# A change to a kernel

A Trainium2 kernel in Tile. Each change is traced through the code before it is run; then its result is given, and at the end why.

## The kernel

This version passes the check below. Parts that the changes do not touch are left out, as marked.

~~~python
from contextlib import ExitStack
import concourse.bass as bass
import concourse.tile as tile
from concourse import mybir
from concourse._compat import with_exitstack
F32 = mybir.dt.float32
BF = mybir.dt.bfloat16
I32 = mybir.dt.int32
AF = mybir.ActivationFunctionType
ALU = mybir.AluOpType
AX = mybir.AxisListType
PSUM = bass.MemoryType.PSUM
# ... lines 13 to 18 left out
FAR = 1e30
@with_exitstack
def general_path(ctx: ExitStack, tc: tile.TileContext, x, src, dst, edge_attr,
                              edge_weight, Wq, bq, Wk, bk, Wv, bv, Wo, bo, lam, out):
    nc = tc.nc
    N, F = x.shape
    E = src.shape[0]
    P = 128
# ... lines 27 to 40 left out
    consts = ctx.enter_context(tc.tile_pool(name="consts", bufs=1))
    dram = ctx.enter_context(tc.tile_pool(name="dram", bufs=1, space=DRAM))
    q_table = dram.tile([NH * P, F], F32, name="q_table")
# ... lines 44 to 46 left out
    nc.gpsimd.iota(jp, pattern=[[1, P]], base=0, channel_multiplier=-1)
    ident = consts.tile([P, P], F32, name="ident")
    nc.vector.tensor_scalar(ident, jp, 0.0, None, op0=ALU.is_equal)
# ... lines 50 to 52 left out
    nc.vector.tensor_scalar(ident_hi, ident, float(P), None, op0=ALU.mult)
# ... lines 54 to 58 left out
    nc.gpsimd.iota(slots, pattern=[[1, P]], base=0, channel_multiplier=0,
                   allow_small_or_imprecise_dtypes=True)
# ... lines 61 to 67 left out
    end = consts.tile([P, NH], F32, name="end")
# ... lines 69 to 72 left out
    for lo in range(0, NH, NPART):
        hi = min(lo + NPART, NH - 1)
# ... lines 75 to 89 left out
        for w, to in ((Wq, wqv[:, 0, :]), (Wv, wqv[:, 1, :]), (Wk, wk), (Wo, wo)):
            w_in = wload.tile([P, F], F32, name="w_in")
# ... lines 92 to 99 left out
    src_i = edges.tile([P, J + 1], I32, name="src_i")
    dst_i = edges.tile([P, J + 1], I32, name="dst_i")
    att = edges.tile([P, J + 1], F32, name="att")
    dst_f = edges.tile([P, J + 1], F32, name="dst_f")
    lo_b = edges.tile([P, J + 1], BF, name="lo_b")
    hi_b = edges.tile([P, J + 1], BF, name="hi_b")
    with tc.tile_pool(name="prep", bufs=1) as prep:
        nc.vector.memset(dst_i[:, J:], 0)
        per_edge(dst, dst_i)
        part = prep.tile([P, J + 1], I32, name="part")
# ... lines 110 to 112 left out
        part = prep.tile([P, J + 1], I32, name="part2")
        nc.vector.tensor_single_scalar(part, dst_i, 7, op=ALU.logical_shift_right)
        nc.vector.tensor_copy(hi_b, part)
        per_edge(src, src_i)
        weight = prep.tile([P, J + 1], F32, name="weight")
        nc.vector.memset(weight[:, J:], 1.0)
        per_edge(edge_weight.rearrange("e o -> (e o)"), weight)
        lam_sb = prep.tile([P, 1], F32, name="lam_sb")
        nc.sync.dma_start(lam_sb, lam[None, :].to_broadcast([P, 1]))
        nc.gpsimd.tensor_tensor(att, weight, lam_sb.to_broadcast([P, J + 1]), op=ALU.pow)
        blank = prep.tile([P, C * R], F32, name="blank")
# ... lines 124 to 135 left out
    with tc.tile_pool(name="node", bufs=2) as node, \
# ... lines 137 to 139 left out
        for lo in range(0, NH, NPART):
            mean = node.tile([P, NPART, 2], F32, name="mean")
            inv = node.tile([P, NPART, 1], F32, name="inv")
            for i in range(NPART):
                stats = node.tile([P, 6], F32, name="stats", bufs=4)
# ... lines 145 to 153 left out
                h_ps = node_ps.tile([P, P], F32, name="h_ps")
# ... lines 155 to 172 left out
        upto = hist.tile([P, NH], F32, name="upto", bufs=1)
        nc.vector.tensor_tensor_scan(upto, degree, zeros, 0.0, op0=ALU.add, op1=ALU.add)
        before_ps = hist_ps.tile([P, 1], F32, name="before_ps")
        nc.tensor.matmul(before_ps, later, upto[:, NH - 1:NH], start=True, stop=True)
        before = hist.tile([P, 1], F32, name="before", bufs=1)
        nc.vector.tensor_copy(before, before_ps)
        nc.vector.tensor_scalar(end, upto, before, None, op0=ALU.add)
# ... lines 180 to 192 left out
    with tc.tile_pool(name="work", bufs=3) as work, \
            tc.tile_pool(name="tables", bufs=3) as tables, \
            tc.tile_pool(name="edge_ps", bufs=1, space=PSUM) as edge_ps:
# ... lines 196 to 203 left out
            qq = work.tile([P, B, 2, F], F32, name="qq", bufs=4)
# ... lines 205 to 225 left out
            at = work.tile([P, 2, B], F32, name="at")
# ... lines 227 to 270 left out
    W = 512
    NB = W // P
    lists = ordered.rearrange("(g s e c) r -> s e g (c r)", g=4, s=NS, e=P)
    kept = states.rearrange("(g s e c) r -> s e g c r", g=4, s=NS, e=P)
    with tc.tile_pool(name="scan", bufs=2) as scan, \
            tc.tile_pool(name="scan_ps", bufs=2, space=PSUM) as scan_ps, \
            tc.tile_pool(name="back_ps", bufs=2, space=PSUM) as back_ps:
# ... lines 278 to 283 left out
                weight = scan.tile([P, NB, 4 * R], F32, name="weight")
# ... lines 285 to 308 left out
                far = scan.tile([P, W], F32, name="far")
# ... lines 310 to 314 left out
                keep = scan.tile([P, W], F32, name="keep")
# ... lines 316 to 331 left out
                    t_ps = back_ps.tile([P, NB, 4, R], F32, name="t_ps")
# ... lines 333 to 338 left out
    with tc.tile_pool(name="ends", bufs=1) as ends, \
            tc.tile_pool(name="fin", bufs=2) as fin, \
            tc.tile_pool(name="fin_ps", bufs=2, space=PSUM) as fin_ps:
# ... lines 342 to 344 left out
        some = ends.tile([P, NH], F32, name="some")
        nc.vector.tensor_scalar(some, degree, 0.0, None, op0=ALU.is_gt)
# ... lines 347 to 355 left out
        rows = to_rows(ends, spot, [P, 4, NH], "rows")
        for lo in range(0, NH, NFIN):
            st = fin.tile([P, NFIN, 4, 3 * R], F32, name="st", bufs=3)
# ... lines 359 to 364 left out
            top = fin.tile([P, NFIN, LOG], F32, name="top")
# ... lines 366 to 399 left out
            for i in range(0, NFIN, B):
                nb = min(B, NFIN - i)
                h_ps = fin_ps.tile([P, B, P], F32, name="h_ps")
# ... lines 403 to 415 left out
            hi = min(lo + NFIN, NH - 1)
# ... lines 417 to 420 left out
def ordered_path(ctx: ExitStack, tc: tile.TileContext, flag, x, src, dst, edge_attr, edge_weight,
                 Wq, bq, Wk, bk, Wv, bv, Wo, bo, lam, out):
    nc = tc.nc
    N, F = x.shape
    E = src.shape[0]
    P = 128
    NI = -(-N // P)
    NP = P * NI
    BE, JN = 512, 4
    NB = -(-E // BE)
    S = 5
    T = (NB + S - 1) // S
    G = T - 1
    RB = 4
    RW = NB // RB
    RC = RB * BE
    EL = E - (NB - 1) * BE
    assert S * G + 1 == NB and NB % RB == 0 and EL % JN == 0
    W = 38
    K3 = 3 * W
    H3 = 3 * HEADS
    R = S * H3
    HEAD = 64
    NU, CU = NI // 2, 7
    CH = 2 * CU
    UN = 2 * P
# ... lines 447 to 452 stand in the diff
                and (s == S - 1 or UN * u <= START * (s + 1) + NEAR)]
    def stored_at(u):
        of = parts_of(u)
        t = -(-(UN * (u + 1) + NEAR - START * of[0]) // RATE)
        return t + 2 if len(of) == 1 and t < T else None
    dram = ctx.enter_context(tc.tile_pool(name="dram", bufs=1, space=DRAM))
# ... lines 459 to 464 stand in the diff
    jp = consts.tile([P, P], I32, name="jp")
    nc.gpsimd.iota(jp, pattern=[[1, P]], base=0, channel_multiplier=-1)
    ident = consts.tile([P, P], F32, name="ident")
    nc.vector.tensor_scalar(ident, jp, 0.0, None, op0=ALU.is_equal)
# ... lines 469 to 474 stand in the diff
    before = consts.tile([P, 1], F32, name="before")
    nc.vector.tensor_scalar(before, third, -1.0, None, op0=ALU.mult)
    ones3 = consts.tile([3, P], BF, name="ones3")
    nc.vector.memset(ones3, 1.0)
    eps = consts.tile([P, 1], F32, name="eps")
    nc.vector.memset(eps, EPS)
    wq, wv, wk, wo = [consts.tile([P, F], F32, name=n) for n in ("wq", "wv", "wk", "wo")]
    b3 = consts.tile([3, 3, F], BF, name="b3")
    bv3, bk3, bo3 = [b3[:, i, None, :].to_broadcast([3, JN, F]) for i in range(3)]
    bq_all = consts.tile([P, F], F32, name="bq_all")
# ... lines 485 to 491 stand in the diff
    shows = consts.tile([K4, JN, S, W], BF, name="shows")
# ... lines 493 to 500 stand in the diff
    load = edges.enter_context(tc.tile_pool(name="load", bufs=2))
    pinned = {}
    def pin(inst):
        engine = str(inst.ins.engine)
        if engine in pinned:
            tc.add_manual_dep(inst.ins, pinned[engine], mybir.DependencyInfo(
                mybir.DependencyClass.NoSync, mybir.DependencyReason.DATA), reason="in order")
        pinned[engine] = inst.ins.name
        return inst
    def rows_in(to, t, q):
        top, cut = (RW - 1) * RC, 96
        pin(q.dma_start(to[0:cut, :], t[:cut * RC].rearrange("(r c) -> r c", c=RC)))
        pin(q.dma_start(to[cut:RW - 1, :], t[cut * RC:top].rearrange("(r c) -> r c", c=RC)))
        pin(q.dma_start(to[RW - 1:RW, :E - top], t[None, top:E]))
    qqs, st, eas, behind, base_v, places = {}, {}, {}, {}, {}, {}
    def block_rows(t):
        lo = t if t < G else t - 1
        return lo, slice(0, S * G) if t < G else slice(1, S * G + 1)
    def fetch(t):
        if t >= T:
            return
        far = load.tile([R, BE + 1], BF, name="far", bufs=4)
        lo = t * BE
# ... lines 524 to 530 stand in the diff
        if t >= G:
            return
        at, part = block_rows(t)
        relb = places[t] = load.tile([P, S, BE], BF, name="relb")
        pin(nc.sync.dma_start(relb, rel_d[part].rearrange("(s b) e -> s b e", b=G)
                              [None, :, at, :].to_broadcast([P, S, BE])))
    def fetch_rows(t, of=range(S)):
        if t >= G:
            return
# ... lines 540 to 547 stand in the diff
            pin(nc.sync.dma_start(
                ea, edge_attr[:end * BE, :].rearrange("(s b p j) f -> p s b (j f)", s=S, b=G, p=P)
                [:, :, t, :]))
# ... lines 551 to 561 stand in the diff
                        reason="close behind the products")
            qqs[g] = qq
    few = {}
    def fetch_few():
        few["i"] = consts.tile([EL, 2], I32, name="few_i")
        for i, t in enumerate((src, dst)):
            pin(nc.sync.dma_start(few["i"][:, i:i + 1], t[end * BE:, None]))
    def gather_few():
        rows = gath.tile([P, JN, F], F32, name="qq")[:EL]
        few["q"], few["ea"] = rows[:, 0:2, :], rows[:, 2, :]
        pin(nc.sync.dma_start(few["ea"], edge_attr[end * BE:, :]))
        for i in range(2):
            pin(nc.gpsimd.indirect_dma_start(
                out=few["q"][:, i, :], out_offset=None, in_=q_table,
                in_offset=bass.IndirectOffsetOnAxis(ap=few["i"][:, i:i + 1], axis=0)))
    def units(t, lo, n, c):
        return t[lo * 2 * P:(lo + n) * 2 * P, :].rearrange("(u p k) c -> p u (k c)", p=P, k=2)
    def nodes_in(to, lo, n, q):
        to = to.rearrange("p (u k) f -> p u (k f)", k=2)
        full = min(lo + n, NU - 1) - lo
        if full < n:
            nc.gpsimd.memset(to[96:, full:, :], 0.0)
            pin(q.dma_start(to[:LAST, full, :],
                            x[(NU - 1) * 2 * P:, :].rearrange("(p k) f -> p (k f)", k=2)))
        pin(q.dma_start(to[:, :full, :], units(x, lo, full, F)))
    with tc.tile_pool(name="prep", bufs=1) as prep, \
# ... lines 588 to 691 stand in the diff
            pin(nc.scalar.copy(to, w_ps))
        def turn_ws():
# ... lines 694 to 700 stand in the diff
            pin(nc.vector.tensor_copy(terms[:, 1], rest))
# ... lines 702 to 713 stand in the diff
            pin(nc.vector.tensor_add(sq, stats[:, :, 2], stats[:, :, 5]))
# ... lines 715 to 740 stand in the diff
            n = len(tiles_of(g))
            q_ps = node_ps.tile([P, JN, F], F32, name="q_ps")
# ... lines 743 to 841 stand in the diff
        if u < NU - 1:
            pin(nc.sync.dma_start(to, units(x, u, 1, F)[:, 0, :]))
        else:
            pin(nc.vector.memset(to[96:, :], 0.0))
            pin(nc.sync.dma_start(to[:LAST, :],
                                  x[u * UN:, :].rearrange("(p k) f -> p (k f)", k=2)))
# ... lines 848 to 855 left out
    class Nodes:
# ... lines 857 to 860 left out
        def load_x(self, to=None):
# ... lines 862 to 864 left out
        def load_sums(self, to=None, more=None):
            self.ab = fin.tile([P, JN, 2, 2 * H3], F32, name="ab", bufs=3) if to is None else to
            for i, u in enumerate(self.of):
                both = slice(2 * i, 2 * i + 2)
                of = parts_of(u)
                def rows(s):
# ... lines 871 to 874 left out
        def normalize(self, lo, hi):
            if lo == 0 and self.h is None:
                self.h = fin.tile([P, JN, F], F32, name="h", bufs=4)
            for b in range(lo, min(hi, self.n)):
                n = 2 * self.of[b // 2] + b % 2
                pin(nc.scalar.activation(self.h[:, b, :], self.x[:, b, :], AF.Relu,
                                         bias=shift[:, n:n + 1], scale=inv[:, n:n + 1]))
# ... lines 882 to 928 left out
    rest = [u for _, u in todo] + [u for u in range(NU) if stored_at(u) is None]
    rest = [Nodes(rest[i:i + 2]) for i in range(0, len(rest), 2)]
    with tc.tile_pool(name="work", bufs=2) as work, \
            tc.tile_pool(name="scan", bufs=2) as scan, \
            tc.tile_pool(name="ps", bufs=1, space=PSUM) as ps:
# ... lines 934 to 987 left out
        for i in range(2):
            ends_t.append(scan.tile([K4, P], BF, name=f"ends_t{i + 2}", bufs=1))
            nc.vector.memset(ends_t[-1][0:1, :], 1.0)
        def small(shape, name):
            return ps.tile(shape, F32, name=name, tag="small", bufs=3)
# ... lines 993 to 1024 left out
        def scan_on(t):
# ... lines 1026 to 1028 left out
            pin(nc.vector.tensor_tensor_scan(u[:, :n], d["far"][:, :n], d["l"] if t < G else l_end,
                                             last.get("u", -FAR), op0=ALU.add, op1=ALU.max))
            last["u"] = u[:, BE - 1:]
            if t > 0:
                head = st[t - 1]["head"] = scan.tile([R, HEAD], F32, name="head")
                pin(nc.vector.tensor_tensor_scan(head[:, ::-1], d["far"][:, HEAD:0:-1],
                                                 u[:, HEAD - 1::-1], -FAR, op0=ALU.add, op1=ALU.max))
        def spread_far(t):
            far_ps = st[t]["far_ps"] = small([R, BE], "far_ps")
            pin(nc.scalar.copy(far_ps, st[t]["far"][:, 1:]))
        def scan_back(t):
            d = st[t]
            if t < G:
                m = d["m"] = scan.tile([R, BE], F32, name="m")
                far = d["far"][:, BE:0:-1] if "far_ps" not in d else d["far_ps"][:, ::-1]
                pin(nc.vector.tensor_tensor_scan(m[:, ::-1], far, d["u"][:, ::-1],
                                                 d["head"][:, 0:1], op0=ALU.add, op1=ALU.max))
            else:
# ... lines 1047 to 1052 stand in the diff
            m_ps = d["mT"] = small([P, JN, R], "m_ps")
            for j in range(JN):
                pin(nc.tensor.transpose(m_ps[:n, j, :], d["m"][:, j:width:JN], ident[:R, :R]))
        def powers(t):
            d = st[t]
            back = d["back"] = work.tile([P, JN, S, 2, H3], F32, name="back")
            mT = d["mT"].rearrange("p j (s c) -> p j s c", s=S)
            if t < G:
                e = back[:, :, :, 0, :]
                pin(nc.vector.tensor_sub(e, lTs[t], mT))
                pin(nc.scalar.activation(e, e, AF.Exp, scale=SCALE))
# ... lines 1064 to 1067 left out
        def weigh_powers(t):
            at, part = block_rows(t)
# ... lines 1070 to 1074 left out
        def select(t):
            at, part = block_rows(t)
# ... lines 1077 to 1089 left out
        def to_rows(t):
# ... lines 1091 to 1099 left out
            rows = work.tile([3 * W, 2, 3, 2 * H3], F32, name="rows")
            pin(nc.scalar.copy(rows, w_ps))
            d["rows"] = rows
        def put_rows(t, of=range(S)):
            for i, (lo, own) in enumerate(trios):
                for k in own:
# ... lines 1106 to 1108 left out
                    first = 1 if t == 0 and s > 0 else 0
                    upto = 1 if t == T - 1 and s < S - 1 else W
# ... lines 1111 to 1118 left out
        def nodes_before(t, s):
            new, old = pairs.get(t - t % 2), pairs.get(t - t % 2 - 2)
# ... lines 1121 to 1124 left out
        def nodes_between(t, s):
            new, old = pairs.get(t - t % 2), pairs.get(t - t % 2 - 2)
# ... lines 1127 to 1149 left out
        def halves(n=2):
            return [gath.tile([P, JN, F], F32, name="qq") for _ in range(n)]
        def begin_rest(at):
            if at in turned:
                late.update(zip(turned[at], halves(len(turned[at]))))
            for r, (of, begin) in enumerate(zip(rest, starts)):
                if at == begin:
                    to, of.h = halves()
                    of.load_x(to)
                if at == begin + 2:
                    of.normalize(0, 4)
# ... lines 1161 to 1167 stand in the diff
                        more = gath.tile([P, JN, F], F32, name="qq").rearrange("p j f -> p (j f)")
                        of.more = more[:, :of.n * 4 * H3].rearrange(
                            "p (k i c) -> p k i c", k=of.n, i=2)
                        pin(nc.gpsimd.memset(of.more, 0.0))
        banks = []
        def hold(of, apart=False):
            if apart:
                of.held = ps.tile([P, JN, F], F32, name="eT_ps", bufs=1)
            else:
                of.held = banks.pop(0)
            of.product(of.held, bv3, wv)
# ... lines 1179 to 1193 left out
        for g in range(end):
# ... lines 1195 to 1231 left out
                fetch_rows(ahead, [k])
            later(put_rows, t - 2 if s == 4 else t - 3, [(s + 1) % S])
            if t == G - 1:
                if 0 < s < 4:
                    select(G - 3 + s)
                elif s == 4:
                    for i in (G - 2, G - 1, G):
# ... lines 1239 to 1245 stand in the diff
                    sums[g][of[0] * UN:(of[0] + len(of)) * UN].rearrange(
                        "(n p) i c -> p n (i c)", p=P),
                    blank[:, None, :].to_broadcast([P, 2 * len(of), 2 * 2 * H3])))
        leaving, last_pair = pairs[G - 3], pairs[G - 1]
        leaving.store()
        put_rows(G - 3, range(1, S))
        turn_logits(G - 1)
        last_pair.scores()
        last_pair.turn(small([P, JN, P], "node_ps"))
        scan_on(G - 1)
        hold(rest[0], True)
# ... lines 1257 to 1273 left out
        for r, of in enumerate(rest):
# ... lines 1275 to 1286 left out
        for r, of in enumerate(rest):
            if of.more is not None:
                some = ends_ab[:, r * JN:r * JN + of.n]
# ... lines 1290 to 1292 left out
        for r, of in enumerate(rest):
# ... lines 1294 to 1304 left out
def kernel_body(ctx: ExitStack, tc: tile.TileContext, x, src, dst, edge_attr,
# ... lines 1306 to 1308 left out
    flags = ctx.enter_context(tc.tile_pool(name="flags", bufs=1))
    flag = flags.tile([1, 1], I32, name="flag")
    ordered_path(tc, flag, *given)
    other = nc.values_load(flag[0:1, 0:1], min_val=0, max_val=1)
# ... lines 1313 to 1316 left out
_OUTS = [((12500, 128), 'float32')]
def kernel(**inputs):
# ... lines 1319 to 1325 left out
    for name in _INS:
        a = _np.ascontiguousarray(inputs[name])
        arrays[f"in_{name}_dram"] = a
        args.append(nc.dram_tensor(f"in_{name}_dram", a.shape, _mybir.dt.from_np(a.dtype), kind="ExternalInput").ap())
    for i, (shape, dtype) in enumerate(_OUTS):
        dt = _mybir.dt.from_np(_np.dtype(dtype))
        args.append(nc.dram_tensor(f"out_{i}_dram", shape, dt, kind="ExternalOutput").ap())
# ... lines 1333 to 1335 left out
    got = tuple(r.results[0][f"out_{i}_dram"] for i in range(len(_OUTS)))
    return got[0]
~~~

## The check

Each version is built for the chip and then run in the instruction-level simulator with its race detector on. The run must end, and the outputs must be finite and agree with the reference within bounds. A version can fail by a data race, a semaphore race, a deadlock, NaN or inf, wrong values, a read of memory that it has not written, or a refusal by the build. The simulator fills memory that was never written with NaN and refuses most reads of bytes that still belong to an earlier tile. Tile gives a tile its slot at its first write; tiles of one tag take their slots in the order in which the code first writes them, while other ready work may be reordered; a deadlock over slots is found when the kernel is built.

## Change 1, to the kernel above

~~~diff
--- before.py
+++ after.py
@@ -447,6 +447,7 @@
     LAST = N // 2 - (NU - 1) * P
     assert NI % 2 == 0 and NU % CU == 0 and N % 2 == 0 and 96 <= LAST < P
     START, RATE, NEAR = round(G * BE * N / E), BE * N // E, 90
+    PACE, CLOSE = BE * N / E, 60
     def parts_of(u):
         return [s for s in range(S)
                 if (s == 0 or START * s - NEAR < UN * (u + 1))
@@ -459,6 +460,7 @@
     q_table = dram.tile([NP, F], F32, name="q_table")
     q3_table = dram.tile([3 * NP, F], BF, name="q3_table")
     rel_d = dram.tile([NB, BE], BF, name="rel_d")
+    base_d = dram.tile([NB], I32, name="base_d")
     far_d = dram.tile([NB * BE + JN], BF, name="far_d")
     sums = [dram.tile([NP, 2, 2 * H3], F32, name=f"sums{i}") for i in range(S)]
     consts = ctx.enter_context(tc.tile_pool(name="consts", bufs=1))
@@ -469,6 +471,9 @@
     third = consts.tile([P, 1], F32, name="third")
     threes = consts.tile([P, W], F32, name="threes")
     nc.gpsimd.iota(threes, pattern=[[3, W]], base=0, channel_multiplier=-1,
+                   allow_small_or_imprecise_dtypes=True)
+    blocks = consts.tile([RW, RB], F32, name="blocks")
+    nc.gpsimd.iota(blocks, pattern=[[1, RB]], base=0, channel_multiplier=RB,
                    allow_small_or_imprecise_dtypes=True)
     nc.vector.tensor_scalar(threes, threes, 0.0, None, op0=ALU.is_le)
     nc.vector.tensor_reduce(third, threes, AX.X, ALU.add)
@@ -485,7 +490,6 @@
     inv = consts.tile([P, NI], F32, name="inv")
     shift = consts.tile([P, NI], F32, name="shift")
     blank = jp.bitcast(F32)[:, :2 * 2 * H3]
-    nc.vector.memset(blank, 0.0)
     src_i = consts.tile([P, NB, JN], I32, name="src_i")
     att_t = consts.tile([P, NB, JN], F32, name="att_t")
     K4 = 1 + S * JN
@@ -493,8 +497,12 @@
     ends_t = [consts.tile([K4, P], BF, name=f"ends_t{i}") for i in range(2)]
     for to in ends_t:
         nc.vector.memset(to[0:1, :], 1.0)
-    bases = consts.tile([1, T, S], I32, name="bases")
-    LOOK, QQ = 12, 19
+    bases = consts.tile([1, NB], I32, name="bases")
+    marks = consts.tile([RW, 4, RB], F32, name="marks")
+    worst = consts.tile([RW, 1], F32, name="worst")
+    LEAD, RAW = 3, 13
+    raw_i = consts.tile([P, LEAD, S, JN], I32, name="raw_i")
+    LOOK, QQ, BEGIN = 20, 22, 12
     end = S * G
     edges = ctx.enter_context(ExitStack())
     gath = edges.enter_context(tc.tile_pool(name="gath", bufs=QQ))
@@ -524,7 +532,7 @@
         of = bass.AP(far_d.tensor, far_d.offset + lo, [[G * BE, S], [0, H3], [1, BE + 1]])
         pin(nc.sync.dma_start(far, of))
         _, base_v[t] = nc.values_load_multi_w_load_instructions(
-            bases[0:1, t, 0:S], engines=[mybir.EngineType.SP], min_val=0, max_val=N - 1,
+            bases[0:1, t:t + (S - 1) * G + 1:G], engines=[mybir.EngineType.SP], min_val=0, max_val=N - 1,
             skip_runtime_bounds_check_because="the indices of nodes are below N")
         st[t] = dict(far=far)
     def fetch_places(t):
@@ -540,8 +548,31 @@
         if 0 in of:
             st[t]["win"] = load.tile([K3, S, F], BF, name="win")
         for s in of:
-            pin(nc.sync.dma_start(st[t]["win"][:, s, :],
-                                  q3_table[bass.ds(base_v[t][s] * 3, K3), :]))
+            win = pin(nc.sync.dma_start(st[t]["win"][:, s, :],
+                                        q3_table[bass.ds(base_v[t][s] * 3, K3), :]))
+            apart(win, [term_stores[u] for u in units_of(s, t)])
+    def units_of(s, t):
+        at = PACE * (s * G + t)
+        lo, hi = at - CLOSE, at + CLOSE + W
+        return range(max(0, int(lo // UN)), min(NU - 1, int(hi // UN)) + 1)
+    term_stores = {}
+    def apart(inst, keep=()):
+        tc.declare_no_dep(inst.ins, group="terms", keep=keep,
+                          reason="rows of other nodes, as checked")
+        tc.add_to_no_dep_group("terms", inst.ins)
+    def put_terms(u, q3):
+        put = pin(nc.sync.dma_start(
+            q3_table[3 * u * UN:3 * (u + 1) * UN, :].rearrange("(p k) f -> p (k f)", k=6),
+            q3.rearrange("p k t f -> p (k t f)")))
+        apart(put)
+        term_stores[u] = put.ins
+    due_at = {}
+    for t in range(G):
+        for s in range(S):
+            for u in units_of(s, t):
+                due_at.setdefault(u, t)
+    first_units = [u for u in sorted(due_at, key=lambda u: (due_at[u], u)) if due_at[u] < 5]
+    other_units = [u for u in sorted(due_at, key=lambda u: (due_at[u], u)) if due_at[u] >= 5]
     def fetch_edges(t):
         if t < G:
             ea = eas[t] = load.tile([P, S, JN * F], F32, name="ea")
@@ -551,11 +582,12 @@
     def gather(g):
         if g < end:
             qq = gath.tile([P, JN, F], F32, name="qq")
+            s, t = g % S, g // S
             for j in range(JN):
+                at = raw_i[:, t, s, j:j + 1] if g < RAW else src_i[:, s * G + t, j:j + 1]
                 rows = pin(nc.gpsimd.indirect_dma_start(
-                    out=qq[:, j, :], out_offset=None, in_=q_table,
-                    in_offset=bass.IndirectOffsetOnAxis(
-                        ap=src_i[:, g % S * G + g // S, j:j + 1], axis=0)))
+                    out=qq[:, j, :], out_offset=None, in_=x if g < RAW else q_table,
+                    in_offset=bass.IndirectOffsetOnAxis(ap=at, axis=0)))
                 if (g - LOOK, j) in behind:
                     tc.add_manual_dep(rows.ins, behind[g - LOOK, j], mybir.DependencyInfo(
                         mybir.DependencyClass.Sync, mybir.DependencyReason.SCHED_ONLY),
@@ -588,104 +620,100 @@
             tc.tile_pool(name="node", bufs=2) as node, \
             tc.tile_pool(name="prep_ps", bufs=2, space=PSUM) as prep_ps, \
             tc.tile_pool(name="node_ps", bufs=3, space=PSUM) as node_ps:
-        lam_sb = prep.tile([RW, 1], F32, name="lam_sb")
-        pin(nc.sync.dma_start(lam_sb, lam[None, :].to_broadcast([RW, 1])))
+        raw_r = prep.tile([S, LEAD * BE], I32, name="raw_r", tag="dst")
+        pin(nc.sync.dma_start(raw_r, bass.AP(src.tensor, src.offset, [[G * BE, S], [1, LEAD * BE]])))
         w_in = prep.tile([P, 4, F], F32, name="w_in")
         pin(nc.sync.dma_start(w_in[:, 0, :], Wq))
-        src_r = prep.tile([RW, RC], I32, name="src_r", tag="step")
-        nc.gpsimd.memset(src_r[96:, :], 0)
-        weight = prep.tile([RW, RC], F32, name="weight")
-        nc.gpsimd.memset(weight[96:, :], 1.0)
-        dst_r = prep.tile([RW, RC + 2], I32, name="dst_r")
-        nc.gpsimd.memset(dst_r[96:, :], N)
-        nc.gpsimd.memset(dst_r[:, 0:1], -1)
         xq = prep.tile([P, NI, F], F32, name="xq")
         LOADS = [0, 2, 4] + list(range(CU, NU + 1, CU))
         for lo, hi in zip(LOADS, LOADS[1:]):
             nodes_in(xq[:, 2 * lo:2 * hi, :], lo, hi - lo, nc.sync)
             if lo == 0:
                 pin(nc.sync.dma_start(bq_all, bq[None, :].to_broadcast([P, F])))
-        rows_in(src_r, src, nc.sync)
-        rows_in(weight, edge_weight.rearrange("e o -> (e o)"), nc.sync)
-        rows_in(dst_r[:, 1:RC + 1], dst, nc.sync)
-        pin(nc.gpsimd.dma_start(dst_r[1:, 0:1], dst[RC - 1:(RW - 1) * RC:RC, None]))
-        pin(nc.gpsimd.dma_start(dst_r[:RW - 1, RC + 1:], dst[RC:(RW - 1) * RC + 1:RC, None]))
-        tops = prep.tile([1, T, S], I32, name="tops")
-        heads = prep.tile([1, T, S], I32, name="heads")
-        b_row = prep.tile([1, 3, F], F32, name="b_row")
-        for i, b in enumerate((bv, bk, bo)):
-            pin(nc.sync.dma_start(b_row[:, i, :], b[None, :]))
-        due = prep.tile([1, T, S], F32, name="due")
-        nc.gpsimd.iota(due, pattern=[[RATE, T], [START, S]], base=0, channel_multiplier=0,
-                       allow_small_or_imprecise_dtypes=True)
-        nc.vector.memset(bases, 0)
-        nc.vector.memset(tops, 0)
-        nc.vector.memset(heads, N)
-        for s in range(S):
-            at = s * G * BE
-            pin(nc.sync.dma_start(bases[:, :, s:s + 1], dst[None, at:at + G * BE + 1:BE, None]))
-            n = min(T, (E - at - HEAD) // BE + 1)
-            pin(nc.sync.dma_start(heads[:, :n, s:s + 1],
-                                  dst[None, at + HEAD - 1:at + (n - 1) * BE + HEAD:BE, None]))
-            n = min(T, (E - at) // BE)
-            pin(nc.sync.dma_start(tops[:, :n, s:s + 1],
-                                  dst[None, at + BE - 1:at + (n - 1) * BE + BE:BE, None]))
-        pin(nc.sync.dma_start(tops[:, T - 1:, S - 1:S], dst[None, E - 1:E, None]))
-        for i, w in enumerate((Wv, Wk, Wo)):
-            pin(nc.gpsimd.dma_start(w_in[:, i + 1, :], w))
-        lam_v = nc.values_load(lam_sb[0:1, 0:1].bitcast(I32))
-        with tc.If(lam_v != 0x3F800000):
-            nc.gpsimd.tensor_tensor(weight, weight, lam_sb.to_broadcast([RW, RC]), op=ALU.pow)
         def show():
             of = prep.tile([K4, JN, S, W], F32, name="of_f", tag="of", bufs=2)
             nc.gpsimd.iota(of, pattern=[[1, JN], [JN, S], [0, W]], base=1, channel_multiplier=-1,
                            allow_small_or_imprecise_dtypes=True)
+            row = prep.tile([1, JN, S, W], F32, name="of_row", tag="of", bufs=2)
+            nc.gpsimd.iota(row, pattern=[[0, JN], [0, S], [1, W]], base=1, channel_multiplier=0,
+                           allow_small_or_imprecise_dtypes=True)
             nc.vector.tensor_scalar(shows, of, 0.0, -1.0, op0=ALU.is_equal, op1=ALU.mult)
-            nc.gpsimd.iota(of[0:1], pattern=[[0, JN], [0, S], [1, W]], base=1, channel_multiplier=0,
-                           allow_small_or_imprecise_dtypes=True)
-            nc.vector.tensor_copy(shows[0:1], of[0:1])
+            nc.vector.tensor_copy(shows[0:1], row)
         show()
+        def raw_indices():
+            of = prep.tile([S, LEAD, P, JN], F32, name="raw_f", tag="weight")
+            for t in range(LEAD):
+                pin(nc.vector.tensor_copy(
+                    of[:, t], raw_r.rearrange("s (t p j) -> s t p j", t=LEAD, j=JN)[:, t]))
+                t_ps = prep_ps.tile([P, JN, S], F32, name="t_ps")
+                for j in range(JN):
+                    pin(nc.tensor.transpose(t_ps[:, j, :], of[:, t, :, j], ident[:S, :S]))
+                pin(nc.vector.tensor_copy(raw_i[:, t], t_ps.rearrange("p j s -> p s j")))
+        raw_indices()
+        for g in range(RAW):
+            gather(g)
+        src_r = prep.tile([RW, RC], I32, name="src_r")
+        weight = prep.tile([RW, RC], F32, name="weight", tag="weight")
+        dst_r = prep.tile([RW, RC + 1], I32, name="dst_r", tag="dst")
+        rest = E - (RW - 1) * RC
+        pin(nc.vector.memset(src_r[96:, rest:], 0))
+        pin(nc.vector.memset(weight[96:, rest:], 1.0))
+        pin(nc.vector.memset(dst_r[96:, 1 + rest:], N))
+        pin(nc.vector.memset(dst_r[:, 0:1], -1))
+        nc.vector.memset(blank, 0.0)
+        rows_in(src_r, src, nc.sync)
+        for i, w in enumerate((Wv, Wk, Wo)):
+            pin(nc.sync.dma_start(w_in[:, i + 1, :], w))
+        rows_in(dst_r[:, 1:], dst, nc.sync)
+        pin(nc.sync.dma_start(dst_r[1:, 0:1], dst[RC - 1:(RW - 1) * RC:RC, None]))
+        rows_in(weight, edge_weight.rearrange("e o -> (e o)"), nc.sync)
+        lam_sb = prep.tile([RW, 1], F32, name="lam_sb")
+        pin(nc.sync.dma_start(lam_sb, lam[None, :].to_broadcast([RW, 1])))
+        b_row = prep.tile([1, 3, F], F32, name="b_row")
+        for i, b in enumerate((bv, bk, bo)):
+            pin(nc.sync.dma_start(b_row[:, i, :], b[None, :]))
+        def powers_of_weights():
+            lam_v = nc.values_load(lam_sb[0:1, 0:1].bitcast(I32))
+            with tc.If(lam_v != 0x3F800000):
+                nc.gpsimd.tensor_tensor(weight, weight, lam_sb.to_broadcast([RW, RC]), op=ALU.pow)
         def turn_edges(of, to, which=range(RB)):
             cols = of.rearrange("r (a p j) -> r a j p", a=RB, j=JN)
             for a in which:
                 t_ps = prep_ps.tile([P, JN, RW], F32, name="t_ps")
                 for j in range(JN):
                     pin(nc.tensor.transpose(t_ps[:, j, :], cols[:, a, j, :], ident[:RW, :RW]))
-                pin(nc.vector.tensor_copy(to[:, a:NB:RB, :], t_ps.rearrange("p j r -> p r j")))
-        dst_f = dst_r.bitcast(F32)
+                pin(nc.scalar.copy(to[:, a:NB:RB, :], t_ps.rearrange("p j r -> p r j")))
         src_f = src_r.bitcast(F32)
-        rel = dst_f[:, 1:RC + 1]
-        got = {}
         def of_tile():
             return prep.tile([P, RC], BF, name="of", bufs=2)[:RW]
         def edges_0():
-            pin(nc.gpsimd.tensor_copy(src_f, src_r))
-            pin(nc.gpsimd.tensor_copy(dst_f, dst_r))
+            pin(nc.vector.tensor_copy(src_f, src_r))
         def edges_1():
             turn_edges(src_f, src_i)
-            step = got["step"] = prep.tile([RW, RC + 1], F32, name="step", tag="step")
-            pin(nc.gpsimd.tensor_sub(step, dst_f[:, 1:], dst_f[:, :RC + 1]))
         def edges_2():
             turn_edges(weight, att_t)
         def edges_3():
-            of = got["cuts"] = of_tile()
-            pin(nc.gpsimd.tensor_scalar(of, got["step"][:, :RC], 0.0, -FAR, op0=ALU.is_gt, op1=ALU.mult))
-            base_c = prep.tile([RW, RB], F32, name="base_c")
-            pin(nc.vector.tensor_copy(base_c, dst_f[:, 1:RC + 1:BE]))
+            for i, lo in enumerate((1, BE, HEAD, 0)):
+                pin(nc.vector.tensor_copy(marks[:, i], dst_r[:, lo:lo + (RB - 1) * BE + 1:BE]))
+            pin(nc.sync.dma_start(base_d.rearrange("(r a) -> r a", a=RB),
+                                  dst_r[:, 1:RC + 1:BE]))
+            rel_b = of_tile().rearrange("r (a e) -> r a e", a=RB)
             for a in range(RB):
-                part = rel[:, a * BE:(a + 1) * BE]
-                pin(nc.vector.tensor_scalar(part, part, base_c[:, a:a + 1], 1.0, op0=ALU.subtract,
-                                            op1=ALU.add))
-            rel_b = got["rel_b"] = of_tile().rearrange("r (a e) -> r a e", a=RB)
-            pin(nc.gpsimd.tensor_copy(rel_b.rearrange("r a (j p) -> r a j p", j=JN),
-                                      rel.rearrange("r (a p j) -> r a j p", a=RB, j=JN)))
+                pin(nc.vector.tensor_scalar(
+                    rel_b[:, a].rearrange("r (j p) -> r p j", j=JN),
+                    dst_r[:, 1 + a * BE:1 + (a + 1) * BE].rearrange("r (p j) -> r p j", j=JN),
+                    marks[:, 0, a:a + 1], 1.0, op0=ALU.subtract, op1=ALU.add))
+            pin(nc.sync.dma_start(rel_d.rearrange("(r a) e -> r a e", a=RB), rel_b))
+            pin(nc.sync.dma_start(bases, base_d[None, :]))
         def edges_4():
-            pin(nc.sync.dma_start(far_d[:NB * BE].rearrange("(r c) -> r c", c=RC), got["cuts"]))
-            pin(nc.sync.dma_start(far_d[None, NB * BE:], got["cuts"][0:1, 0:JN]))
-            pin(nc.sync.dma_start(rel_d.rearrange("(r a) e -> r a e", a=RB), got["rel_b"]))
-        def edges_5():
-            bad = got["bad"] = prep.tile([RW, 1], F32, name="bad")
-            pin(nc.vector.tensor_reduce(bad, got["step"][:, :RC], AX.X, ALU.min))
+            cuts = of_tile()
+            pin(nc.vector.tensor_tensor(cuts, dst_r[:, 1:], dst_r[:, :RC], op=ALU.is_gt))
+            far_b = of_tile()
+            pin(nc.scalar.mul(far_b, cuts, -FAR))
+            pin(nc.sync.dma_start(far_d[:NB * BE].rearrange("(r c) -> r c", c=RC), far_b))
+            pin(nc.sync.dma_start(far_d[None, NB * BE:], far_b[0:1, 0:JN]))
+            pin(nc.vector.scalar_tensor_tensor(cuts, dst_r[:, 1:], 0.0, dst_r[:, :RC], op0=ALU.add,
+                                               op1=ALU.is_lt, accum_out=worst))
         def turn_w(i, to):
             w_ps = prep_ps.tile([P, F], F32, name="t_ps")
             pin(nc.tensor.transpose(w_ps, w_in[:, i, :], ident))
@@ -694,7 +722,7 @@
             for i, to in ((1, wv), (2, wk), (3, wo)):
                 turn_w(i, to)
         def biases():
-            terms = prep.tile([1, 3, 3, F], BF, name="terms", tag="terms")
+            terms = prep.tile([1, 3, 3, F], BF, name="terms")
             rest = prep.tile([1, 3, F], F32, name="rest")
             pin(nc.vector.tensor_copy(terms[:, 0], b_row))
             pin(nc.vector.tensor_sub(rest, b_row, terms[:, 0]))
@@ -702,12 +730,26 @@
             pin(nc.vector.tensor_sub(terms[:, 2], rest, terms[:, 1]))
             for i in range(3):
                 pin(nc.sync.dma_start(b3[i:i + 1], terms[:, i]))
-        def statistics(lo, hi):
+        GN = -(-NI // JN)
+        NT = NI + RAW * JN
+        invs = prep.tile([P, RAW * JN], F32, name="invs")
+        shifts = prep.tile([P, RAW * JN], F32, name="shifts")
+        def tile_at(i):
+            return xq[:, i, :] if i < NI else qqs[(i - NI) // JN][:, (i - NI) % JN, :]
+        def columns(of, more, lo, hi):
+            return of[:, lo:hi] if lo < NI else more[:, lo - NI:hi - NI]
+        def count(i):
+            batch = batches[0]
+            lo, hi = batch
+            if i == lo:
+                made["stats"] = node.tile([P, CH, 6], F32, name="stats", bufs=2)
+            pin(nc.vector.bn_stats(made["stats"][:, i - lo, :], tile_at(i)))
+            if i < hi - 1:
+                return
+            batches.pop(0)
             n = hi - lo
-            stats = node.tile([P, CH, 6], F32, name="stats", bufs=1)[:, :n]
-            for i in range(n):
-                pin(nc.vector.bn_stats(stats[:, i, :], xq[:, lo + i, :]))
-            sums3 = node.tile([P, 3, CH], F32, name="sums3", bufs=4)[:, :, :n]
+            stats = made["stats"][:, :n]
+            sums3 = node.tile([P, 3, CH], F32, name="sums3", bufs=2)[:, :, :n]
             total, apart, sq = sums3[:, 0], sums3[:, 1], sums3[:, 2]
             pin(nc.vector.tensor_add(total, stats[:, :, 1], stats[:, :, 4]))
             pin(nc.vector.tensor_sub(apart, stats[:, :, 1], stats[:, :, 4]))
@@ -715,26 +757,26 @@
             pin(nc.vector.scalar_tensor_tensor(apart, apart, F / 4.0, apart, op0=ALU.mult,
                                                op1=ALU.mult))
             pin(nc.vector.tensor_add(sq, sq, apart))
-            return lo, hi, total, sq
-        def scale(lo, hi, total, sq):
-            of = inv[:, lo:hi]
+            of = columns(inv, invs, lo, hi)
             pin(nc.scalar.activation(of, sq, AF.Sqrt, bias=eps, scale=1.0 / F))
             pin(nc.vector.reciprocal(of, of))
-            pin(nc.vector.scalar_tensor_tensor(shift[:, lo:hi], total, -0.5, of, op0=ALU.mult,
-                                               op1=ALU.mult))
-        GN = -(-NI // JN)
+            pin(nc.vector.scalar_tensor_tensor(columns(shift, shifts, lo, hi), total, -0.5, of,
+                                               op0=ALU.mult, op1=ALU.mult))
         hTs = {}
         def tiles_of(g):
+            if g >= GN:
+                return range(NI + (g - GN) * JN, NI + (g - GN + 1) * JN)
             return range(g * JN, min(NI, (g + 1) * JN))
         def rectify(g):
             for i in tiles_of(g):
-                pin(nc.scalar.activation(xq[:, i, :], xq[:, i, :], AF.Relu, bias=shift[:, i:i + 1],
-                                         scale=inv[:, i:i + 1]))
+                pin(nc.scalar.activation(tile_at(i), tile_at(i), AF.Relu,
+                                         bias=columns(shift, shifts, i, i + 1),
+                                         scale=columns(inv, invs, i, i + 1)))
         def turn_h(g):
             n = len(tiles_of(g))
             h_ps = node_ps.tile([P, JN, P], F32, name="h_ps")
             for b, i in enumerate(tiles_of(g)):
-                pin(nc.tensor.transpose(h_ps[:, b, :], xq[:, i, :], ident))
+                pin(nc.tensor.transpose(h_ps[:, b, :], tile_at(i), ident))
             hT = hTs[g] = node.tile([P, JN, P], F32, name="hT", bufs=2)
             pin(nc.scalar.copy(hT[:, :n], h_ps[:, :n]))
         def nodes_q(g):
@@ -743,99 +785,67 @@
             for b in range(n):
                 pin(nc.tensor.matmul(q_ps[:, b, :], hTs[g][:, b, :], wq, start=(b == 0),
                                      stop=(b == n - 1)))
-            q = xq[:, g * JN:g * JN + n, :]
+            q = xq[:, g * JN:g * JN + n, :] if g < GN else qqs[g - GN]
             pin(nc.vector.tensor_add(q, q_ps[:, :n], bq_all[:, None, :].to_broadcast([P, n, F])))
-            pin(nc.sync.dma_start(units(q_table, g * 2, n // 2, F),
-                                  q.rearrange("p (u k) f -> p u (k f)", k=2)))
+            if g < GN:
+                pin(nc.sync.dma_start(units(q_table, g * 2, n // 2, F),
+                                      q.rearrange("p (u k) f -> p u (k f)", k=2)))
             del hTs[g]
         q3s = {}
-        def terms_q(g):
-            if g < GN:
-                n = len(tiles_of(g))
-                q = xq[:, g * JN:g * JN + n, :]
-                q3 = node.tile([P, JN, 3, F], BF, name="q3", bufs=4)
-                q3 = q3s[g] = q3[:, :n]
+        def terms_of(u, half):
+            q = xq[:, 2 * u:2 * u + 2, :]
+            if half == 0:
+                q3 = q3s[u] = node.tile([P, 2, 3, F], BF, name="q3", bufs=3)
                 pin(nc.scalar.copy(q3[:, :, 0, :], q))
                 pin(nc.vector.tensor_sub(q, q, q3[:, :, 0, :]))
-            if g > 0:
-                n = len(tiles_of(g - 1))
-                q = xq[:, (g - 1) * JN:(g - 1) * JN + n, :]
-                q3 = q3s.pop(g - 1)
+            else:
+                q3 = q3s.pop(u)
                 pin(nc.scalar.copy(q3[:, :, 1, :], q))
                 pin(nc.vector.tensor_sub(q3[:, :, 2, :], q, q3[:, :, 1, :]))
-                lo = (g - 1) * JN * P
-                pin(nc.sync.dma_start(
-                    q3_table[3 * lo:3 * (lo + n * P), :].rearrange("(u p k) f -> p u (k f)", p=P, k=6),
-                    q3.rearrange("p (u k) t f -> p u (k t f)", k=2)))
-        side = {0: edges_0, 4: turn_ws, 6: biases, 9: edges_1, 15: edges_2, 18: edges_3}
+                put_terms(u, q3)
+        side = {3: turn_ws, 8: biases, 9: edges_0, 12: edges_1, 19: powers_of_weights}
         turn_w(0, wq)
-        parts = [(2 * lo, 2 * hi) for lo, hi in zip(LOADS, LOADS[1:])]
-        measured = []
-        def measure(upto):
-            while parts and parts[0][0] < (upto + 1) * JN:
-                measured.append(statistics(*parts.pop(0)))
-        def ready(upto):
-            while measured and measured[0][0] < (upto + 1) * JN:
-                scale(*measured.pop(0))
-        measure(1)
-        ready(1)
-        for g in range(-2, GN):
-            if g + 2 < GN:
+        made = {}
+        bounds = [0, 4, 8] + list(range(20, NI, 12)) + [NI] + list(range(NI + 8, NT, 8)) + [NT]
+        batches = list(zip(bounds, bounds[1:]))
+        counted = [0]
+        def count_upto(upto):
+            while counted[0] < min(upto, NT):
+                count(counted[0])
+                counted[0] += 1
+        count_upto(8)
+        new = list(first_units)
+        for g in range(-2, GN + RAW):
+            if g + 2 < GN + RAW:
                 rectify(g + 2)
-            if 0 <= g + 1 < GN:
+            if 0 <= g + 1 < GN + RAW:
                 turn_h(g + 1)
             if g >= 0:
                 nodes_q(g)
-            ready(g + 4)
-            measure(g + 6 + min(max(g, 0), 6))
+            count_upto(8 + 4 * (g + 3))
             if g in side:
                 side[g]()
-            if g == 9:
+            if g == 10:
                 fetch_edges(0)
                 fetch_few()
-        for g in range(LOOK):
-            gather(g)
-        gather_few()
-        edges_4()
-        for g in range(GN + 1):
-            terms_q(g)
-            if g == 3:
+            r = g - GN
+            if r == -1:
+                for b in range(RAW, LOOK):
+                    gather(b)
+                gather_few()
+                edges_3()
+            if r >= 0 and r < len(new):
+                terms_of(new[r], 0)
+            if 0 < r <= len(new):
+                terms_of(new[r - 1], 1)
+            if r == 3:
+                fetch_places(0)
+            if r == 4:
+                edges_4()
                 fetch(0)
-                fetch_places(0)
-            if g == 2:
-                edges_5()
-        bad = got["bad"]
-        found = prep.tile([1, 8], F32, name="found")
-        bad_ps = prep_ps.tile([1, P], F32, name="t_ps")
-        pin(nc.tensor.transpose(bad_ps[:, :RW], bad, ident[:RW, :RW]))
-        nc.vector.tensor_reduce(found[:, 0:1], bad_ps[:, :RW], AX.X, ALU.min)
-        nc.vector.tensor_scalar(found[:, 0:1], found[:, 0:1], 0.0, None, op0=ALU.is_lt)
-        base_f = prep.tile([1, T, S], F32, name="base_f", tag="terms")
-        pin(nc.vector.tensor_copy(base_f, bases))
-        top_f = tops.bitcast(F32)
-        pin(nc.vector.tensor_copy(top_f, tops))
-        head_f = heads.bitcast(F32)
-        pin(nc.vector.tensor_copy(head_f, heads))
-        nc.vector.tensor_sub(head_f[:, 1:], head_f[:, 1:], top_f[:, :T - 1])
-        nc.vector.tensor_reduce(found[:, 6:7], head_f[:, 1:].rearrange("o t s -> o (t s)"), AX.X, ALU.min)
-        nc.vector.tensor_scalar(found[:, 6:7], found[:, 6:7], 0.5, None, op0=ALU.is_lt)
-        nc.vector.tensor_sub(top_f, top_f, base_f)
-        nc.vector.tensor_reduce(found[:, 1:2], top_f.rearrange("o t s -> o (t s)"), AX.X, ALU.max)
-        nc.vector.tensor_scalar(found[:, 1:2], found[:, 1:2], float(W) - 0.5, None, op0=ALU.is_gt)
-        halo = prep.tile([1, 8], F32, name="halo")
-        nc.vector.tensor_tensor(halo[:, 1:S], base_f[:, 0, 1:S], base_f[:, 1, 1:S], op=ALU.is_equal)
-        nc.vector.tensor_reduce(found[:, 2:3], halo[:, 1:S], AX.X, ALU.max)
-        nc.vector.tensor_sub(halo[:, 0:S - 2], base_f[:, 1, 2:S], base_f[:, 0, 1:S - 1])
-        nc.vector.tensor_scalar(halo[:, 0:S - 2], halo[:, 0:S - 2], float(W) - 0.5, None, op0=ALU.is_lt)
-        nc.vector.tensor_reduce(found[:, 3:4], halo[:, 0:S - 2], AX.X, ALU.max)
-        far = top_f
-        nc.vector.tensor_sub(far, base_f, due)
-        nc.vector.tensor_reduce(found[:, 4:5], far, AX.XY, ALU.min)
-        nc.vector.tensor_scalar(found[:, 4:5], found[:, 4:5], -float(NEAR), None, op0=ALU.is_lt)
-        nc.vector.tensor_reduce(found[:, 5:6], far[:, 0:2], AX.XY, ALU.max)
-        nc.vector.tensor_scalar(found[:, 5:6], found[:, 5:6], float(NEAR), None, op0=ALU.is_gt)
-        nc.vector.tensor_reduce(found[:, 7:8], found[:, 0:7], AX.X, ALU.max)
-        nc.vector.tensor_copy(flag, found[:, 7:8])
+            if r == 6:
+                edges_2()
+        assert len(new) < RAW
     fin = ctx.enter_context(tc.tile_pool(name="fin", bufs=2))
     def unit_in(to, u):
         to = to.rearrange("p k f -> p (k f)")
@@ -1047,6 +1057,59 @@
                 head = st[t - 1]["head"]
                 m = d["m"] = scan.tile([R, HEAD], F32, name="m_end", bufs=1)
                 pin(nc.vector.tensor_sub(m, head, l_end))
+        held = {}
+        def other_terms(t, s):
+            if s == 0 and other_units and due_at[other_units[0]] <= t + 5:
+                held["u"] = other_units.pop(0)
+            if not held:
+                return
+            u = held["u"]
+            if s == 0:
+                held["q"] = work.tile([P, 2, F], F32, name="more_q", bufs=1)
+                pin(nc.sync.dma_start(held["q"].rearrange("p k f -> p (k f)"),
+                                      units(q_table, u, 1, F)[:, 0, :]))
+            elif s == 2:
+                q3 = held["q3"] = work.tile([P, 2, 3, F], BF, name="more_q3", bufs=1)
+                pin(nc.scalar.copy(q3[:, :, 0, :], held["q"]))
+                pin(nc.vector.tensor_sub(held["q"], held["q"], q3[:, :, 0, :]))
+            elif s == 3:
+                pin(nc.scalar.copy(held["q3"][:, :, 1, :], held["q"]))
+                pin(nc.vector.tensor_sub(held["q3"][:, :, 2, :], held["q"], held["q3"][:, :, 1, :]))
+                put_terms(u, held["q3"])
+                held.clear()
+        def examine():
+            n = 5
+            seen = scan.tile([RW, n, RB], F32, name="seen", bufs=1)
+            base, top, first, prev = [marks[:, i] for i in range(4)]
+            pin(nc.vector.tensor_sub(seen[:, 0], top, base))
+            pin(nc.vector.tensor_scalar(seen[:, 0], seen[:, 0], float(W) - 0.5, None, op0=ALU.is_gt))
+            pin(nc.vector.tensor_sub(seen[:, 1], first, prev))
+            pin(nc.vector.tensor_scalar(seen[:, 1], seen[:, 1], 0.5, None, op0=ALU.is_lt))
+            pin(nc.vector.scalar_tensor_tensor(seen[:, 4], blocks, -PACE, base, op0=ALU.mult,
+                                               op1=ALU.add))
+            pin(nc.vector.tensor_scalar(seen[:, 2], seen[:, 4], CLOSE - 1.0, None, op0=ALU.is_gt))
+            pin(nc.vector.tensor_scalar(seen[:, 3], seen[:, 4], 1.0 - CLOSE, None, op0=ALU.is_lt))
+            pin(nc.vector.tensor_scalar(seen[:, 4], worst.to_broadcast([RW, RB]), 0.5, None,
+                                        op0=ALU.is_gt))
+            some = scan.tile([RW, 1], F32, name="some", bufs=1)
+            pin(nc.vector.tensor_reduce(some, seen.rearrange("r i a -> r (i a)"), AX.X, ALU.max))
+            some_ps = small([1, RW], "some_ps")
+            pin(nc.tensor.transpose(some_ps, some, ident[:RW, :RW]))
+            found = scan.tile([1, 8], F32, name="found", bufs=1)
+            pin(nc.vector.tensor_reduce(found[:, 0:1], some_ps, AX.X, ALU.max))
+            halo = scan.tile([1, 2, S], F32, name="halo", bufs=1)
+            edge = scan.tile([1, 2, S], F32, name="edge", bufs=1)
+            for i in range(2):
+                pin(nc.vector.tensor_copy(edge[:, i], bases[:, i:i + (S - 1) * G + 1:G]))
+            pin(nc.vector.tensor_tensor(halo[:, 0, 1:S], edge[:, 0, 1:S], edge[:, 1, 1:S],
+                                        op=ALU.is_equal))
+            pin(nc.vector.tensor_reduce(found[:, 1:2], halo[:, 0, 1:S], AX.X, ALU.max))
+            pin(nc.vector.tensor_sub(halo[:, 1, 0:S - 2], edge[:, 1, 2:S], edge[:, 0, 1:S - 1]))
+            pin(nc.vector.tensor_scalar(halo[:, 1, 0:S - 2], halo[:, 1, 0:S - 2], float(W) - 0.5, None,
+                                        op0=ALU.is_lt))
+            pin(nc.vector.tensor_reduce(found[:, 2:3], halo[:, 1, 0:S - 2], AX.X, ALU.max))
+            pin(nc.vector.tensor_reduce(found[:, 3:4], found[:, 0:3], AX.X, ALU.max))
+            pin(nc.vector.tensor_copy(flag, found[:, 3:4]))
         def turn_max(t):
             d = st[t]
             n, width = (P, BE) if t < G else (HEAD // JN, HEAD)
@@ -1161,7 +1224,7 @@
                 if at == begin + 3:
                     of.hT = late[r]
                     of.turn(small([P, JN, P], "node_ps"))
-            if at == LOOK - 1:
+            if at == BEGIN - 1:
                 for of in rest:
                     of.more = None
                     if any(len(parts_of(u)) > 1 for u in of.of):
@@ -1239,7 +1302,10 @@
                         show_ends(i)
             behind[g + 1, 3] = pinned[products]
             nodes_between(t, s)
-            begin_rest(g - (end - LOOK))
+            other_terms(t, s)
+            if g == 12 * S:
+                examine()
+            begin_rest(g - (end - BEGIN))
             if g < S:
                 of = [u for u in range(NU) if g in parts_of(u)]
                 pin(nc.scalar.dma_start(
~~~

### Trace

1. Hunks, in order.
   - Constants: PACE and CLOSE; `base_d` in DRAM; `blocks` iota; `bases` becomes [1, NB]; `marks`, `worst`, `raw_i`; LOOK 12→20, QQ 19→22, BEGIN 12; the `blank` memset moves.
   - `fetch` strides through `bases`. `fetch_rows` goes through `apart`, with `units_of`, `put_terms`, `due_at` and a unit order.
   - `gather`: the first RAW=13 blocks read rows of `x` through `raw_i`.
   - Prep: new loads, `raw_indices`, tags "dst" and "weight" shared, edge stages rewritten, and the flag logic removed.
   - Statistics: `count`/`count_upto` with `batches` replace `statistics`/`scale`; `rectify`, `turn_h` and `nodes_q` cover 13 further groups on qq tiles; `terms_of` works by unit.
   - Main loop: `other_terms`, `examine`, BEGIN in place of LOOK.

2. Sizes. N=12500 gives NI=98, NP=12544, NU=49. E is not printed. NB=S*G+1, NB%4==0 and the `[96:]` slices limit it; E=212500 (NB=416, G=83, RW=104, RC=2048, EL=20) satisfies every assertion and is used as a working value. The finding in step 8 depends only on NI, JN and printed bounds.

3. Raw indices. `raw_r` is [5,1536] and its last index is 4*83*512+1535, below E. Each transpose reads `of[:, t, :, j]` ([5,128]) into `t_ps[:, j, :]` ([128,5]), and the copy fills `raw_i[:, t]`. `gather(g)` for g=0..12 reads t=0..2, inside LEAD=3, and all three t are written before the gather loop. Does the tag reuse stall? `dst_r` follows `raw_r`, and `weight` follows `raw_f`; the last readers of both come earlier on the pinned queues. No cycle.

4. Edges. `marks` columns 1, 512, 64 and 0 give the first, last and 64th positions and the previous element; the last slice ends at 512+1537=2049, the width of `dst_r`. Row 103 has its tail filled by the memset from column 1+1556, and `dst_r[1:, 0:1]` receives 103 values. Row 0 keeps -1. `cuts` and `far_b` take the two "of" slots after `rel_b` is released. `worst` is written in `edges_4`, before `examine`. ScalarE now writes int32 from PSUM in `turn_edges`; the values are whole numbers and the destination is SBUF. `bases` is loaded from `base_d` after its store, and t=83 reaches index 415. These close.

5. Is every unit stored before a window names it in `keep`? With PACE=30.12, units due at t=0 are 0, 9, 10, 19, 29, 38, 39; then 20 at 1 and 30 at 3: nine, below RAW=13, all finished by r=9. Others fall due at 5, 6, 8, 10, 12, 14, 14, 16 and so on, and `due_at[other_units[0]] <= t + 5` pops one per t, so unit 40 is stored at t=0, s=3. A double (14, 14) puts the second at t=10. The line that sets `ahead` is left out, but the stores lead by about four t. The rows checked, base within 59 of PACE*block plus 38, lie inside at-60..at+98. Closes on the printed lines, up to `ahead`.

6. Slots of qq: 20 blocks plus the few rows make 21 of 22 before the loop. The call of `gather` in the loop is left out, so its margin is not decided here.

7. `examine`: `base`, `top`, `first`, `prev` come from `marks`. `found[:, 0:3]` is fully written before its reduce, and the transposed `some` is [104,1] to [1,104]. `halo` matches the old test through `bases[:, i:i+333:83]`. Closes.

8. Statistics against `rectify`. Does each `rectify` find its columns of `inv` and `shift` written? The bounds are `[0, 4, 8] + list(range(20, NI, 12)) + ...`, so the batches are (0,4), (4,8), (8,20), (20,32), and so on. `count` returns early on `if i < hi - 1`, so batch (8,20) writes `inv[:, 8:20]` only when i=19 is counted.
   - Before the loop: `count_upto(8)`; columns 0..7 are written.
   - g=-2: `rectify(0)` reads columns 0..3, written. Then `count_upto(8 + 4*1)` = 12; tiles 8..11 get `bn_stats`, no columns.
   - g=-1: `rectify(1)` reads 4..7, written. Then `count_upto(16)`; still no columns.
   - g=0: `rectify(2)` comes first in the body and reads columns 8..11 as `bias` and `scale`. The count stands at 16; tile 19 is not counted. `count_upto(20)` follows only later in this trip.

9. Could something else supply those bytes? `inv` and `shift` are consts tiles, and the printed writers are the activation, `reciprocal` and `scalar_tensor_tensor` in `count`. `columns(inv, invs, 8, 9)` gives `inv[:, 8:9]`, as 8<98. Could scheduling move the write ahead? Tile orders accesses from the traced program, so a read traced before the write becomes a WAR pair: the write waits for the read. In addition `rectify` overwrites tiles 8..11 in place, although their `bn_stats` were taken earlier, so only the columns are missing.

10. Is it a first-trip accident? At g=3, `rectify(5)` reads columns 20..23; the count before it is 8+4*5=28 and batch (20,32) needs 32, so these are missing too. At g=1, `rectify(3)` reads 12..15 with the count at 20, which is fine. In the last stretch, at g=22, `rectify(24)` reads 96..97 with the count at 104, past 98, fine; at g=23, `rectify(25)` reads `invs` columns 0..3 (batch 98..106) with the count at 108, fine. The fault begins at g=0 and recurs with the 12-wide batches.

11. How it shows. The slot of `inv` exists, because columns 0..7 were written, so the build can place the tile. The consts pool opens early, so columns 8..11 most likely hold never-written bytes, filled with NaN by the simulator. The read by ScalarE at `rectify(2)` is the first event; if not refused there, NaN would enter `xq` through scale and bias. The Trainium skill's ScalarE page states ACTIVATE applies scale and bias before the function, so those bytes matter directly.

12. Weighing. The remaining suspicions (the `ahead` distance, qq margin) are possible at most; the read of `inv[:, 8:12]` and `shift[:, 8:12]` before their batch is written holds on every schedule and comes early in prep. The forecast is a read of memory never written, with NaN as the other name for the same event.

Verdict before the run: it reads memory that it has not written, or goes out of bounds (chance of passing: 4 in 100).

### Result

The version read memory that it had not written, or went out of bounds.

~~~text
RuntimeError: Attempt to read data for sbuf tensor shift_98 (id: 22) accessed memory that's uninitialized
~~~

## Trying a fix

Steps 8 and 10 found it: `shift_98` is the 98-column `shift` that `rectify(2)` takes as bias. A repair can have batch (8,20), and each later batch of 12, finished one trip sooner; four more counted tiles do that and keep the batches.

~~~diff
--- before.py
+++ after.py
@@ -823,5 +823,5 @@
             if g >= 0:
                 nodes_q(g)
-            count_upto(8 + 4 * (g + 3))
+            count_upto(12 + 4 * (g + 3))
             if g in side:
                 side[g]()
~~~

Before `rectify(k)` the count now stands at 12 + 4k, capped at `NT`: 20 for k=2, 32 for k=5, 44 for k=8. The widest batch ends at 4k + 12, so every column is written; the groups of `qqs` have more margin. No tile or slot is added, and statistics still precede the overwrite. The left-out `ahead` line, the numeric bounds and simulator races may still hide a second fault. Chance of passing: 82 in 100.

The patched version passed the check.

The run confirms the earlier count under the whole check; the patched version was not run on a chip. The patch cures the read before its write and gives up no part of the change; shorter batches in `bounds` would also serve. "Before `rectify(k)` the count now stands at 12 + 4k" fails for k=0, where it is 8. "the groups of `qqs` have more margin" fails for `rectify(37)`: 150 counted, 150 needed.

## Why change 1 failed

The rule comes from the code: `if i < hi - 1: return` delays all columns of a batch to its last tile, so a `rectify` is safe only when the count has reached the end of the batch that it reads.

Before the change, `ready` picked batches by their start and `scale` wrote all of a batch's columns in one call. The call `ready(g + 4)` ran at least one trip before the `rectify` that needed them, so the width of a batch did not matter.

The shortfall also returns at tiles 32, 44, 56, 68 and 80, but not at 92, whose batch ends at 98 with the count at 100.

A chip would be harmed too (not run): the read precedes the write in the traced program, so leftover bytes would serve as scale and bias of those nodes.

The trace in hindsight. The forecast was right, by the right cause. Steps 8 and 10 decided it, and both hold when recounted.

The result settles the doubt of step 11 whether the first event is a refused read or a NaN: it is a refused read, on `shift`. Step 2 took E as a working value, and steps 3 to 5 and 7 use it. Steps 5 and 6 left `ahead` and the loop's `gather` call to left-out lines. The patched version's pass speaks for those places too, without proving each margin. No second fault showed.

To carry over. When per-item statistics are collected in batches and finish only at a batch's last item, compare, trip by trip, the count reached before each consumer with the end of the batch the consumer reads, above all at the start of each batch, where its end is farthest off.
